# A change to a kernel

A Trainium2 kernel in Tile. Each change is traced through the code before it is run; then its result is given, and at the end why.

## The inputs

From the reference program:

~~~python
kernel_name = 'mk_adaln_ffn_d1_seqx_r4_cbbf86'
_drawn_inputs = setup_inputs
def setup_inputs(seed: int=0):
    np.random.seed(seed)
    _w = jnp.asarray
    def _rec_inputs():
        import jax
        import jax.numpy as jnp
        _rk = jax.random.key(seed)
        x = -7.109e-05 + 0.9999 * jax.random.normal(jax.random.fold_in(_rk, 1), (64, 64, 1024), jnp.float32)
        _lenS = 64 - jax.random.randint(jax.random.fold_in(_rk, 7), (64,), 0, max(1, 64 // 4) + 1, jnp.int32)
        _lenS2 = 64 - jax.random.randint(jax.random.fold_in(_rk, 8), (64,), 0, max(1, 64 // 4) + 1, jnp.int32)
        itok_B_0_15 = jax.random.randint(jax.random.fold_in(_rk, 11), (64,), 0, 16, jnp.int32)
        return (x, itok_B_0_15)
    x, itok_B_0_15 = _rec_inputs()
    def _L0_cond_setup():
        import jax, jax.numpy as jnp
        import numpy as np
        B, C, T = (64, 64, 1024)
        S, D = (16, 64)
        key = jax.random.key(seed)
        k1, k2, k3 = jax.random.split(key, 3)
        x = jax.random.normal(k1, (B, C, T), dtype=jnp.float32)
        condition = jax.random.randint(k2, (B,), 0, S, dtype=jnp.int64)
        bound = float(np.sqrt(6.0 / C))
        weights = jax.random.uniform(k3, (S, C, D), dtype=jnp.float32, minval=-bound, maxval=bound)
        return {'x': x, 'condition': condition, 'weights': weights}
    _L0_cond_all = _L0_cond_setup()
    _L0_cond_in = {k: v for k, v in _L0_cond_all.items() if k in ('weights',)}
    del _L0_cond_all
    def _L0_ffn_setup():
        import jax, jax.numpy as jnp
        import numpy as np
        NUM_EXPERTS = 4
        HIDDEN = 1024
        RANK = 8
        ALPHA = 8.0
        SCALE = ALPHA / RANK
        key = jax.random.key(seed)
        ks = jax.random.split(key, 6)
        B, T, H, E, R = (4, 1024, HIDDEN, NUM_EXPERTS, RANK)
        x = jax.random.normal(ks[0], (B, T, H), dtype=jnp.float32)
        W_up = jax.random.normal(ks[1], (H, H), dtype=jnp.float32) / np.sqrt(H)
        gate_w = jax.random.normal(ks[2], (E, H), dtype=jnp.float32) / np.sqrt(H)
        expert_bias = jnp.zeros((E,), dtype=jnp.float32)
        lora_A = jax.random.normal(ks[3], (E, R, H), dtype=jnp.float32) / np.sqrt(H)
        lora_B = jax.random.normal(ks[4], (E, H, R), dtype=jnp.float32) * 0.01
        return {'x': x, 'W_up': W_up, 'gate_w': gate_w, 'expert_bias': expert_bias, 'lora_A': lora_A, 'lora_B': lora_B}
    _L0_ffn_all = _L0_ffn_setup()
    _L0_ffn_in = {k: v for k, v in _L0_ffn_all.items() if k in ('W_up', 'gate_w', 'expert_bias', 'lora_A', 'lora_B')}
    del _L0_ffn_all
    return {'x': x, 'itok_B_0_15': itok_B_0_15, 'L0_cond_weights': _L0_cond_in['weights'], 'L0_ffn_W_up': _L0_ffn_in['W_up'], 'L0_ffn_gate_w': _L0_ffn_in['gate_w'], 'L0_ffn_expert_bias': _L0_ffn_in['expert_bias'], 'L0_ffn_lora_A': _L0_ffn_in['lora_A'], 'L0_ffn_lora_B': _L0_ffn_in['lora_B']}
def setup_inputs(seed=0):
    import zlib
    import numpy as np
    out = dict(_drawn_inputs(seed))
    spreads = {'L0_ffn_expert_bias': (0.0, 0.1)}
    factors = {}
    for name, (base, spread) in spreads.items():
        noise = np.random.default_rng([zlib.crc32(name.encode()), seed]).standard_normal(out[name].shape)
        drawn = base * np.exp(spread * noise) if base else spread * noise
        out[name] = jnp.asarray(drawn.astype(out[name].dtype))
    for name, factor in factors.items():
        out[name] = (out[name] * factor).astype(out[name].dtype)
    return out
~~~

## The kernel

This version passes the check below.

~~~python
from contextlib import ExitStack
import concourse.bass as bass
import concourse.tile as tile
from concourse import mybir
from concourse.masks import make_identity
from concourse._compat import with_exitstack
F32 = mybir.dt.float32
F32R = mybir.dt.float32r
BF16 = mybir.dt.bfloat16
I32 = mybir.dt.int32
ALU = mybir.AluOpType
AX = mybir.AxisListType
P = 128
KC = 8
E, R = 4, 8
ER = E * R
G = E + ER
WIDTHS = (354, 354, 352)
STARTS = (0, 354, 708)
NW = 1060
WARM = 32
GATE = (("lg", E), ("mx", 1), ("sc", E), ("m2", 1), ("zm", ER))
HALVES = (slice(0, 64), slice(64, 128))
BANKS = {"ups": 3, "dps": 2}
class InOrder:
    def __init__(self, tc, engine):
        self.tc, self.engine = tc, engine
    def __getattr__(self, name):
        fn = getattr(self.engine, name)
        return lambda *a, **k: self.tc.keep_in_program_order(fn(*a, **k))
@with_exitstack
def kernel_body(
    ctx: ExitStack,
    tc: tile.TileContext,
    x: bass.AP,
    xt: bass.AP,
    cond: bass.AP,
    cw: bass.AP,
    w: bass.AP,
    bias: bass.AP,
    lb: bass.AP,
    out: bass.AP,
):
    nc = tc.nc
    NP = x.shape[0]
    tensor, vector, scalar, pool = (
        InOrder(tc, e) for e in (nc.tensor, nc.vector, nc.scalar, nc.gpsimd)
    )
    cpool = ctx.enter_context(tc.tile_pool(name="const", bufs=1))
    stage = ctx.enter_context(tc.tile_pool(name="stage", bufs=6))
    xtp = ctx.enter_context(tc.tile_pool(name="xt", bufs=3))
    xsp = ctx.enter_context(tc.tile_pool(name="xsplit", bufs=3))
    xnp = ctx.enter_context(tc.tile_pool(name="xn", bufs=3))
    up = ctx.enter_context(tc.tile_pool(name="u", bufs=2))
    op = ctx.enter_context(tc.tile_pool(name="o", bufs=3))
    wsp = ctx.enter_context(tc.tile_pool(name="wsel", bufs=3))
    bdp = ctx.enter_context(tc.tile_pool(name="bd", bufs=3))
    sp = ctx.enter_context(tc.tile_pool(name="small", bufs=2))
    sidep = ctx.enter_context(tc.tile_pool(name="side", bufs=2))
    psum = ctx.enter_context(tc.tile_pool(name="ps", bufs=1, space=bass.MemoryType.PSUM))
    wh = [cpool.tile([P, KC, WIDTHS[j]], F32R, name=f"wh{j}") for j in range(3)]
    wl = [cpool.tile([P, KC, WIDTHS[j]], F32R, name=f"wl{j}") for j in range(3)]
    def split(hi, lo, src, engine=vector):
        scalar.copy(hi, src)
        engine.tensor_sub(lo, src, hi.bitcast(F32))
    ws, xts, xs, xns, ys, us, qs, zs, wsel, bd = ({} for _ in range(10))
    def load_x(i):
        t = xts[i] = xtp.tile([P, KC, P], F32, name="xt_sb")
        nc.sync.dma_start(t, xt[i])
    def split_x(i, k, engine=vector):
        if k.start == 0:
            xs[i] = [xsp.tile([P, KC, P], F32R, name=m) for m in ("xh", "xl")]
        h, lo = xs[i]
        split(h[:, k], lo[:, k], xts[i][:, k], engine)
    def load_xn(i):
        n = xnp.tile([P, KC * P], F32, name="xn")
        nc.sync.dma_start(n, x[i])
        xns[i] = n
    def load_w(j, k0, n=2):
        t = ws[j, k0] = stage.tile([P, 2, 354], F32, name="w_sb")[:, :n, : WIDTHS[j]]
        nc.sync.dma_start(t, w[j][:, k0 : k0 + n])
    def split_w(j, k0, n=2, engine=vector):
        split(wh[j][:, k0 : k0 + n], wl[j][:, k0 : k0 + n], ws.pop((j, k0)), engine)
    def main(pairs, j, hooks=(), names=("ups", "ups")):
        n = WIDTHS[j]
        ps = {i: psum.tile([P, 512], F32, name=m, bufs=BANKS[m]) for i, m in zip(pairs, names)}
        for k in range(KC):
            for i in pairs:
                h, lo = xs[i]
                o = ps[i][:, :n]
                tensor.matmul(o, h[:, k], wh[j][:, k], start=(k == 0), stop=False)
                tensor.matmul(o, h[:, k], wl[j][:, k], start=False, stop=False)
                tensor.matmul(o, lo[:, k], wh[j][:, k], start=False, stop=(k == KC - 1))
            for kk, fn in hooks:
                if kk == k:
                    fn()
        c = slice(STARTS[j], STARTS[j] + n)
        for i in pairs:
            if i == NP - 1 and j > 0:
                split(us[i][0][:, c], us[i][1][:, c], ps[i][:, :n])
                continue
            if j == 0:
                us[i] = [up.tile([P, NW], F32R, name=f"u{hf}") for hf in range(2)]
            for u, p in zip(us[i], HALVES):
                scalar.copy(u[p, c], ps[i][p, :n])
            for u, p, r in zip(us[i], HALVES, HALVES[::-1]):
                vector.tensor_sub(u[r, c], ps[i][p, :n], u[p, c].bitcast(F32))
    def load_cond(i):
        t = wsel[i] = wsp.tile([P, 2, 64], F32, name="wsel")
        for hf in range(2):
            pool.indirect_dma_start(
                out=t[:, hf],
                out_offset=None,
                in_=cw,
                in_offset=bass.IndirectOffsetOnAxis(ap=idx[:, 2 * i + hf : 2 * i + hf + 1], axis=0),
            )
    def split_cond(i):
        b = bd[i] = bdp.tile([P, 4, 64], F32R, name="bd")
        t = wsel.pop(i)
        split(b[:, 0:4:3], b[:, 1:3], t)
        if i == NP - 1:
            for hf, p in enumerate(HALVES):
                split(lastbd[p, 0, p], lastbd[p, 1, p], t[p, hf])
    def apply_cond(i, j):
        n = WIDTHS[j]
        c = slice(STARTS[j], STARTS[j] + n)
        s = slice(G if j == 0 else 0, n)
        d = slice(STARTS[j] + s.start - G, STARTS[j] + n - G)
        if j == 0:
            ys[i] = op.tile([P, KC * P], F32, name="y")
        side = sidep.tile([P, 354], F32, name="side")
        os_ = []
        for hf in range(2):
            o = psum.tile([P, 512], F32, name=f"o{hf}")
            b = bd[i][:, 2 * hf : 2 * hf + 2]
            tensor.matmul(o[:, :n], b, us[i][hf][:, c], start=True, stop=True)
            os_.append(o)
        o0, o1 = os_
        p0, p1 = HALVES
        scalar.copy(side[p0, :n], o0[p1, :n])
        vector.tensor_add(ys[i][p1, d], o1[p1, s], xns[i][p1, d])
        if j == 0:
            q = qs[i] = sp.tile([P, G], F32, name="q")
            vector.tensor_copy(q[p1], o1[p1, :G])
        scalar.copy(side[p1, :n], o1[p0, :n])
        vector.tensor_add(ys[i][p0, d], o0[p0, s], xns[i][p0, d])
        if j == 0:
            vector.tensor_copy(q[p0], o0[p0, :G])
            vector.tensor_add(q, q, side[:, :G])
        pool.tensor_add(ys[i][:, d], ys[i][:, d], side[:, s])
    def apply_whole(j):
        i, n = NP - 1, WIDTHS[j]
        h, lo = (u[:, STARTS[j] : STARTS[j] + n] for u in us[i])
        c = slice(STARTS[j] - G, STARTS[j] + n - G)
        o = psum.tile([P, 512], F32, name=f"o{j - 1}")[:, :n]
        tensor.matmul(o, lastbd[:, 0], h, start=True, stop=False)
        tensor.matmul(o, lastbd[:, 1], h, start=False, stop=False)
        tensor.matmul(o, lastbd[:, 0], lo, start=False, stop=True)
        vector.tensor_add(ys[i][:, c], o, xns[i][:, c])
        if j == 2:
            nc.sync.dma_start(out[i, :, c], ys[i][:, c])
    def gate(*pairs):
        t = {}
        for i in pairs:
            t[i] = {m: sp.tile([P, n], F32, name=m) for m, n in GATE}
            zs[i] = sp.tile([P, 3, ER], F32, name="z3")
        for i in pairs:
            vector.tensor_add(t[i]["lg"], qs[i][:, :E], bias_sb)
        for i in pairs:
            vector.reduce_max(t[i]["mx"], t[i]["lg"], AX.X)
        for i in pairs:
            vector.scalar_tensor_tensor(
                t[i]["sc"], t[i]["lg"], t[i]["mx"], rank, ALU.is_equal, ALU.mult
            )
        for i in pairs:
            vector.reduce_max(t[i]["m2"], t[i]["sc"], AX.X)
        for i in pairs:
            vector.scalar_tensor_tensor(
                t[i]["zm"].rearrange("p (e r) -> p e r", e=E),
                t[i]["sc"].unsqueeze(2).to_broadcast([P, E, R]),
                t[i]["m2"],
                qs.pop(i)[:, E:G].rearrange("p (e r) -> p e r", e=E),
                ALU.is_equal,
                ALU.mult,
            )
        for i in pairs:
            vector.tensor_copy(zs[i], t[i]["zm"].unsqueeze(1).to_broadcast([P, 3, ER]))
    def turn(i):
        zp = psum.tile([P, 512], F32, name="zps")
        tensor.transpose(zp[: 3 * ER, :P], zs[i].rearrange("p a b -> p (a b)"), ident)
        zt = zs[i] = sp.tile([3 * ER, P], F32R, name="zt", bufs=4)
        scalar.copy(zt, zp[: 3 * ER, :P])
        p = slice(2 * ER, 3 * ER)
        vector.tensor_sub(zt[p], zp[p, :P], zt[p].bitcast(F32))
    def delta(i, hf):
        o = psum.tile([P, 512], F32, name="dps", bufs=BANKS["dps"])
        d = slice(512 * hf, 512 * hf + 512)
        tensor.matmul(o, zs[i], b3[:, d], start=True, stop=True)
        y = ys[i]
        if i < NP - 1:
            vector.tensor_add(y[:, d], y[:, d], o)
            if hf == 1:
                nc.sync.dma_start(out[i], y)
            return
        n, m = xns[i], STARTS[2] - G - 512 * hf
        e = slice(d.start, d.start + min(m, 512))
        vector.tensor_add(y[:, e], y[:, e], o[:, : e.stop - e.start])
        if hf == 1:
            vector.tensor_add(n[:, e.stop :], n[:, e.stop :], o[:, m:])
            nc.sync.dma_start(out[i, :, : e.stop], y[:, : e.stop])
    warm = cpool.tile([P, P], BF16, name="warm")
    vector.memset(warm, 0.0)
    wps = psum.tile([P, 512], F32, name="zps")
    for a in range(WARM):
        tensor.matmul(wps[:, :128], warm, warm, start=True, stop=True)
    cond_sb = cpool.tile([P, 2 * NP], I32, name="cond_sb")
    x2 = cpool.tile([P, 2, KC, P], F32, name="x2")
    x2h = cpool.tile([P, 2, KC, P], F32R, name="x2h")
    x2l = cpool.tile([P, 2, KC, P], F32R, name="x2l")
    for k0, n in ((0, 1), (1, 1), (2, 2), (4, 2), (6, 2)):
        load_w(0, k0, n)
        split_w(0, k0, n)
        if k0 == 1:
            nc.sync.dma_start(cond_sb, cond.to_broadcast([P, 2 * NP]))
        k = slice(k0, k0 + n)
        nc.sync.dma_start(x2[:, :, k], xt[:2, :, k].rearrange("i p k r -> p i k r"))
        split(x2h[:, :, k], x2l[:, :, k], x2[:, :, k])
    for i in range(2):
        xs[i] = x2h[:, i], x2l[:, i]
    row = cpool.tile([P, 1], I32, name="row")
    for p in HALVES:
        pool.iota(row[p], pattern=[[0, 1]], base=0, channel_multiplier=1)
    rowf = cpool.tile([P, 1], F32, name="rowf")
    pool.tensor_copy(rowf, row)
    lastbd = cpool.tile([P, 2, P], F32R, name="lastbd")
    idx = cpool.tile([P, 2 * NP], I32, name="idx")
    pool.tensor_scalar(idx, cond_sb, 64.0, rowf, ALU.mult, ALU.add)
    for i in range(3):
        load_cond(i)
    ident = cpool.tile([P, P], F32, name="ident")
    make_identity(nc, ident)
    rank = cpool.tile([P, E], F32, name="rank")
    for e in range(E):
        pool.memset(rank[:, e : e + 1], float(E - e))
    bias_sb = cpool.tile([P, E], F32, name="bias_sb")
    pool.dma_start(bias_sb, bias.to_broadcast([P, E]))
    for k in range(0, KC, 2):
        load_w(1, k)
    load_w(2, 0)
    for i in range(2):
        load_xn(i)
    load_w(2, 2)
    halves = slice(0, KC // 2), slice(KC // 2, KC)
    def at(k, fn, *args):
        return k, lambda: fn(*args)
    main(
        (0, 1),
        0,
        (at(5, split_w, 1, 0), at(6, split_w, 1, 2), at(7, split_cond, 0), at(7, split_w, 1, 4)),
    )
    split_w(1, 6)
    for k in (4, 6):
        load_w(2, k)
    b3f = cpool.tile([3 * ER, KC * P], F32, name="b3f")
    for a in range(3):
        nc.sync.dma_start(b3f[ER * a : ER * a + ER], lb)
    b3 = cpool.tile([3 * ER, KC * P], F32R, name="b3")
    for i in range(2, 4):
        load_x(i)
    def split_b():
        scalar.copy(b3, b3f)
        p = slice(ER, 2 * ER)
        pool.tensor_sub(b3[p], b3f[p], b3[p].bitcast(F32))
    main(
        (0, 1),
        1,
        (
            at(1, split_w, 2, 0),
            at(2, split_cond, 1),
            at(4, apply_cond, 0, 0),
            at(5, split_w, 2, 2, 2, pool),
            at(6, apply_cond, 1, 0),
            at(7, split_w, 2, 4, 2, pool),
            at(7, split_w, 2, 6, 2, pool),
        ),
        ("ups", "dps"),
    )
    for p, q in zip(HALVES, HALVES[::-1]):
        pool.memset(lastbd[p, :, q].bitcast(F32), 0.0)
    main(
        (0, 1),
        2,
        (
            at(3, apply_cond, 0, 1),
            at(3, gate, 0, 1),
            at(4, split_x, 2, halves[0]),
            at(5, split_x, 2, halves[1]),
            at(6, apply_cond, 1, 1),
        ),
    )
    load_cond(3)
    main(
        (2,),
        0,
        (
            at(0, turn, 0),
            at(1, split_cond, 2),
            at(5, apply_cond, 0, 2),
            at(5, split_x, 3, halves[0]),
        ),
    )
    for i in range(2, NP):
        last = i == NP - 1
        if i > 2:
            h = [at(2, turn, i - 1)]
            if last:
                h += [at(5, delta, i - 1, 0), at(6, apply_cond, i - 1, 2)]
            else:
                h += [
                    at(3, split_x, i + 1, halves[0]),
                    at(5 if i > 3 else 6, apply_cond, i - 1, 2),
                    at(7, delta, i - 1, 0),
                ]
            if i == 3:
                h += [at(1, delta, 0, 1)]
            main((i,), 0, h)
        load_xn(i)
        if i + 2 < NP:
            load_x(i + 2)
            load_cond(i + 2)
        if last:
            h = [at(3, delta, i - 1, 1), at(4, apply_cond, i, 0), at(6, gate, i)]
        elif i == 2:
            h = [
                at(1, turn, 1),
                at(2, apply_cond, 1, 2),
                at(4, split_x, 3, halves[1]),
                at(5, split_b),
                at(7, apply_cond, 2, 0),
            ]
        else:
            h = [
                at(3, split_x, i + 1, halves[1]),
                at(5, apply_cond, i, 0),
                at(7, delta, i - 1, 1),
            ]
            if i == 3:
                h += [at(2, delta, 1, 0)]
        main((i,), 1, h)
        if last:
            h = [at(3, turn, i), at(3, apply_whole, 1), at(5, delta, i, 0), at(6, delta, i, 1)]
        else:
            h = [at(0, gate, i), at(3, split_cond, i + 1), at(5 if i > 2 else 7, apply_cond, i, 1)]
            if i == 2:
                h += [at(7, delta, 0, 0)]
            if i == 3:
                h += [at(6, delta, 1, 1)]
        main((i,), 2, h)
    apply_whole(2)
_OUTS = [((64, 64, 1024), 'float32')]
def kernel(**inputs):
    import numpy as _np
    import concourse.bacc as _bacc
    import concourse.tile as _tile
    from concourse import mybir as _mybir
    from concourse.bass_utils import run_bass_kernel_spmd as _run
    a = {n: _np.asarray(v) for n, v in inputs.items()}
    NP = 32
    x = a["x"].reshape(NP, P, KC * P)
    xt = x.reshape(NP, P, KC, P).transpose(0, 3, 2, 1)
    w = _np.concatenate(
        [a["L0_ffn_gate_w"], a["L0_ffn_lora_A"].reshape(ER, KC * P), a["L0_ffn_W_up"]]
    )
    w = w.T.reshape(KC, P, NW).transpose(1, 0, 2)
    arrays = {
        "x": x,
        "xt": xt,
        "cond": a["itok_B_0_15"].reshape(1, 2 * NP),
        "cw": a["L0_cond_weights"].reshape(16 * 64, 64),
        **{f"w{j}": w[:, :, STARTS[j] : STARTS[j] + WIDTHS[j]] for j in range(3)},
        "bias": a["L0_ffn_expert_bias"].reshape(1, E),
        "lb": a["L0_ffn_lora_B"].transpose(0, 2, 1).reshape(ER, KC * P),
    }
    arrays = {f"in_{n}_dram": _np.ascontiguousarray(v) for n, v in arrays.items()}
    nc = _bacc.Bacc("TRN2", target_bir_lowering=False, num_devices=1)
    args = {
        n: nc.dram_tensor(n, v.shape, _mybir.dt.from_np(v.dtype), kind="ExternalInput").ap()
        for n, v in arrays.items()
    }
    g = lambda n: args[f"in_{n}_dram"]
    y = nc.dram_tensor("out_0_dram", (NP, P, KC * P), F32, kind="ExternalOutput").ap()
    with _tile.TileContext(nc) as tc:
        kernel_body(
            tc, g("x"), g("xt"), g("cond"), g("cw"), [g("w0"), g("w1"), g("w2")], g("bias"), g("lb"), y
        )
    r = _run(nc, [arrays], core_ids=[0])
    return r.results[0]["out_0_dram"].reshape(64, 64, 1024)
~~~

## The check

Each version is built for the chip and then run in the instruction-level simulator with its race detector on. The run must end, and the outputs must be finite and agree with the reference within bounds. A version can fail by a data race, a semaphore race, a deadlock, NaN or inf, wrong values, a read of memory that it has not written, or a refusal by the build. The simulator fills memory that was never written with NaN and refuses most reads of bytes that still belong to an earlier tile. Tile gives a tile its slot at its first write; tiles of one tag take their slots in the order in which the code first writes them, while other ready work may be reordered; a deadlock over slots is found when the kernel is built. The race detector takes semaphore waits and drains, with what follows from them, as order. Queue order serves between TensorE's matmuls and transposes, except in the row-tile case below; on another engine it does not order a compute instruction's write after an earlier compute instruction's read, whatever the distance. It also counts as data races, when nothing orders them, two engines on one PSUM bank and 32-partition quadrant, reads included; two matmuls from different row tiles of one tiling mode into one bank and quadrant; and two Pool instructions in which different Q7 cores both read or both write the same 16 partitions, the cores being counted from each operand's start partition. A wait on an engine's compute instruction covers its earlier compute instructions. Most reads of SBUF or PSUM bytes last written under another tensor's name are refused, padding included.

## Change 1, to the kernel above

~~~diff
--- before.py
+++ after.py
@@ -12,16 +12,19 @@
 AX = mybir.AxisListType
 P = 128
 KC = 8
+KH = KC // 2
+H = KC * P
 E, R = 4, 8
 ER = E * R
 G = E + ER
-WIDTHS = (354, 354, 352)
-STARTS = (0, 354, 708)
-NW = 1060
+NW = G + H
+NB = NW // 2
+CUT = 264
+LEFT = 512 - CUT
+COLS = ((0, 354), (354, 354), (708, 352))
 WARM = 32
 GATE = (("lg", E), ("mx", 1), ("sc", E), ("m2", 1), ("zm", ER))
 HALVES = (slice(0, 64), slice(64, 128))
-BANKS = {"ups": 3, "dps": 2}
 class InOrder:
     def __init__(self, tc, engine):
         self.tc, self.engine = tc, engine
@@ -43,320 +46,382 @@
 ):
     nc = tc.nc
     NP = x.shape[0]
+    NG = NP // 2
     tensor, vector, scalar, pool = (
         InOrder(tc, e) for e in (nc.tensor, nc.vector, nc.scalar, nc.gpsimd)
     )
     cpool = ctx.enter_context(tc.tile_pool(name="const", bufs=1))
-    stage = ctx.enter_context(tc.tile_pool(name="stage", bufs=6))
-    xtp = ctx.enter_context(tc.tile_pool(name="xt", bufs=3))
-    xsp = ctx.enter_context(tc.tile_pool(name="xsplit", bufs=3))
-    xnp = ctx.enter_context(tc.tile_pool(name="xn", bufs=3))
+    xp = ctx.enter_context(tc.tile_pool(name="xhalf", bufs=6))
+    ap = ctx.enter_context(tc.tile_pool(name="a", bufs=4))
+    tp = ctx.enter_context(tc.tile_pool(name="t", bufs=10))
     up = ctx.enter_context(tc.tile_pool(name="u", bufs=2))
-    op = ctx.enter_context(tc.tile_pool(name="o", bufs=3))
+    yp = ctx.enter_context(tc.tile_pool(name="y", bufs=3))
     wsp = ctx.enter_context(tc.tile_pool(name="wsel", bufs=3))
-    bdp = ctx.enter_context(tc.tile_pool(name="bd", bufs=3))
     sp = ctx.enter_context(tc.tile_pool(name="small", bufs=2))
-    sidep = ctx.enter_context(tc.tile_pool(name="side", bufs=2))
     psum = ctx.enter_context(tc.tile_pool(name="ps", bufs=1, space=bass.MemoryType.PSUM))
-    wh = [cpool.tile([P, KC, WIDTHS[j]], F32R, name=f"wh{j}") for j in range(3)]
-    wl = [cpool.tile([P, KC, WIDTHS[j]], F32R, name=f"wl{j}") for j in range(3)]
-    def split(hi, lo, src, engine=vector):
-        scalar.copy(hi, src)
-        engine.tensor_sub(lo, src, hi.bitcast(F32))
-    ws, xts, xs, xns, ys, us, qs, zs, wsel, bd = ({} for _ in range(10))
-    def load_x(i):
-        t = xts[i] = xtp.tile([P, KC, P], F32, name="xt_sb")
-        nc.sync.dma_start(t, xt[i])
-    def split_x(i, k, engine=vector):
+    BLOCKS = ("B11", "B21", "T1", "B22", "T2", "T3", "T4")
+    wh = {b: cpool.tile([P, KH, NB], F32R, name=f"h{b}") for b in BLOCKS}
+    wl = {b: cpool.tile([P, KH, NB], F32R, name=f"l{b}") for b in BLOCKS}
+    raw, As, us, ys, wsel, zs, os_, ts = ({} for _ in range(8))
+    def temp(name):
+        return tp.tile([P, NB], F32, name=name, tag="t")
+    def load_half(i, hf):
+        t = raw[i, hf] = xp.tile([P, KH, P], F32, name="xh", tag="xh")
+        nc.sync.dma_start(t, xt[i][:, KH * hf : KH * hf + KH])
+    def sums(g, name):
+        a, b = 2 * g, 2 * g + 1
+        t = tp.tile([P, KH, P], F32, name=name, tag="t")
+        f, one, two = {
+            "S1": (pool.tensor_add, (b, 0), (b, 1)),
+            "S2": (pool.tensor_sub, (g, "S1"), (a, 0)),
+            "S3": (pool.tensor_sub, (a, 0), (b, 0)),
+            "S4": (pool.tensor_sub, (a, 1), (g, "S2")),
+        }[name]
+        f(t, raw[one], raw[two])
+        raw[g, name] = t
+    def source(g, name):
+        return {
+            "A11": (2 * g, 0),
+            "A12": (2 * g, 1),
+            "A21": (2 * g + 1, 0),
+            "A22": (2 * g + 1, 1),
+        }.get(name, (g, name))
+    def split_a(g, name, k=slice(0, KH)):
         if k.start == 0:
-            xs[i] = [xsp.tile([P, KC, P], F32R, name=m) for m in ("xh", "xl")]
-        h, lo = xs[i]
-        split(h[:, k], lo[:, k], xts[i][:, k], engine)
-    def load_xn(i):
-        n = xnp.tile([P, KC * P], F32, name="xn")
-        nc.sync.dma_start(n, x[i])
-        xns[i] = n
-    def load_w(j, k0, n=2):
-        t = ws[j, k0] = stage.tile([P, 2, 354], F32, name="w_sb")[:, :n, : WIDTHS[j]]
-        nc.sync.dma_start(t, w[j][:, k0 : k0 + n])
-    def split_w(j, k0, n=2, engine=vector):
-        split(wh[j][:, k0 : k0 + n], wl[j][:, k0 : k0 + n], ws.pop((j, k0)), engine)
-    def main(pairs, j, hooks=(), names=("ups", "ups")):
-        n = WIDTHS[j]
-        ps = {i: psum.tile([P, 512], F32, name=m, bufs=BANKS[m]) for i, m in zip(pairs, names)}
-        for k in range(KC):
-            for i in pairs:
-                h, lo = xs[i]
-                o = ps[i][:, :n]
-                tensor.matmul(o, h[:, k], wh[j][:, k], start=(k == 0), stop=False)
-                tensor.matmul(o, h[:, k], wl[j][:, k], start=False, stop=False)
-                tensor.matmul(o, lo[:, k], wh[j][:, k], start=False, stop=(k == KC - 1))
-            for kk, fn in hooks:
+            As[g, name] = [ap.tile([P, KH, P], F32R, name=m, tag=m) for m in ("ah", "al")]
+        h, lo = As[g, name]
+        src = raw[source(g, name)]
+        scalar.copy(h[:, k], src[:, k])
+        vector.tensor_sub(lo[:, k], src[:, k], h[:, k].bitcast(F32))
+    def load_b(q, k):
+        t = raw[q, k] = temp("wraw")
+        i, j = int(q[1]) - 1, int(q[2]) - 1
+        nc.sync.dma_start(t, w[j][:, KH * i + k])
+    def split_b(q, k):
+        scalar.copy(wh[q][:, k], raw[q, k])
+        vector.tensor_sub(wl[q][:, k], raw[q, k], wh[q][:, k].bitcast(F32))
+    def sum_b(q, k, engine=pool):
+        t = raw[q, k] = temp(q)
+        f, one, two = {
+            "T1": (engine.tensor_sub, "B12", "B11"),
+            "T3": (engine.tensor_sub, "B22", "B12"),
+            "T2": (engine.tensor_add, "T3", "B11"),
+            "T4": (engine.tensor_sub, "B21", "T2"),
+        }[q]
+        f(t, raw[one, k], raw[two, k])
+    def chain():
+        return psum.tile([P, 1024], F32, name="c", tag="c", bufs=3)
+    def product(c, g, a, b, first, hooks):
+        h, lo = As[g, a]
+        for k in range(KH):
+            for o, n in ((c[:, LEFT:512], slice(0, CUT)), (c[:, 512 : LEFT + NB], slice(CUT, NB))):
+                for m, (l, r) in enumerate(((h, wh[b]), (h, wl[b]), (lo, wh[b]))):
+                    tensor.matmul(
+                        o,
+                        l[:, k],
+                        r[:, k, n],
+                        start=first and k == 0 and m == 0,
+                        stop=k == KH - 1 and m == 2,
+                        skip_group_check=True,
+                    )
+            for kk, fn, *args in hooks:
                 if kk == k:
-                    fn()
-        c = slice(STARTS[j], STARTS[j] + n)
-        for i in pairs:
-            if i == NP - 1 and j > 0:
-                split(us[i][0][:, c], us[i][1][:, c], ps[i][:, :n])
-                continue
-            if j == 0:
-                us[i] = [up.tile([P, NW], F32R, name=f"u{hf}") for hf in range(2)]
-            for u, p in zip(us[i], HALVES):
-                scalar.copy(u[p, c], ps[i][p, :n])
-            for u, p, r in zip(us[i], HALVES, HALVES[::-1]):
-                vector.tensor_sub(u[r, c], ps[i][p, :n], u[p, c].bitcast(F32))
+                    fn(*args)
+    def body(c):
+        return c[:, LEFT : LEFT + NB]
+    def u_tiles(i):
+        if i not in us:
+            us[i] = [up.tile([P, NW], F32R, name=m, tag=m) for m in ("uh", "ul")]
+        return us[i]
+    def u_split(i, hf, src, engine):
+        n = slice(NB * hf, NB * hf + NB)
+        h, lo = u_tiles(i)
+        scalar.copy(h[:, n], src)
+        engine.tensor_sub(lo[:, n], src, h[:, n].bitcast(F32))
+    def u_of(i, hf, c):
+        u_split(i, hf, body(c), vector)
+    def u_sum(i, hf, c, t):
+        s = temp("usum")
+        vector.tensor_add(s, body(c), t)
+        u_split(i, hf, s, pool)
+    def keep(key, c):
+        t = ts[key] = temp("t")
+        scalar.copy(t, body(c))
+    def keep_sum(key, c, t):
+        s = ts[key] = temp("t")
+        vector.tensor_add(s, body(c), ts[t])
+    def load_y(i):
+        ys[i] = yp.tile([P, H], F32, name="y", tag="y")
+        nc.sync.dma_start(ys[i], x[i])
     def load_cond(i):
-        t = wsel[i] = wsp.tile([P, 2, 64], F32, name="wsel")
-        for hf in range(2):
-            pool.indirect_dma_start(
-                out=t[:, hf],
-                out_offset=None,
-                in_=cw,
-                in_offset=bass.IndirectOffsetOnAxis(ap=idx[:, 2 * i + hf : 2 * i + hf + 1], axis=0),
+        t = wsel[i] = wsp.tile([P, 64], F32, name="wsel")
+        pool.indirect_dma_start(
+            out=t,
+            out_offset=None,
+            in_=cw,
+            in_offset=bass.IndirectOffsetOnAxis(ap=idx[:, i : i + 1], axis=0),
+        )
+    def split_cond(i):
+        b, t = bd[i % len(bd)], wsel.pop(i)
+        for p in HALVES:
+            scalar.copy(b[p, 0, p], t[p])
+            vector.tensor_sub(b[p, 1, p], t[p], b[p, 0, p].bitcast(F32))
+    def place():
+        return psum.tile([P, 512], F32, name="o", tag="o", bufs=2)
+    def apply(i, j):
+        c0, n = COLS[j]
+        c = slice(c0, c0 + n)
+        b = bd[i % len(bd)]
+        uh, ul = us[i]
+        o = os_[i, j] = place()
+        for m, (l, r) in enumerate(((b[:, 0], uh), (b[:, 1], uh), (b[:, 0], ul))):
+            tensor.matmul(
+                o[:, :n], l, r[:, c], start=m == 0, stop=m == 2, skip_group_check=True
             )
-    def split_cond(i):
-        b = bd[i] = bdp.tile([P, 4, 64], F32R, name="bd")
-        t = wsel.pop(i)
-        split(b[:, 0:4:3], b[:, 1:3], t)
-        if i == NP - 1:
-            for hf, p in enumerate(HALVES):
-                split(lastbd[p, 0, p], lastbd[p, 1, p], t[p, hf])
-    def apply_cond(i, j):
-        n = WIDTHS[j]
-        c = slice(STARTS[j], STARTS[j] + n)
-        s = slice(G if j == 0 else 0, n)
-        d = slice(STARTS[j] + s.start - G, STARTS[j] + n - G)
-        if j == 0:
-            ys[i] = op.tile([P, KC * P], F32, name="y")
-        side = sidep.tile([P, 354], F32, name="side")
-        os_ = []
-        for hf in range(2):
-            o = psum.tile([P, 512], F32, name=f"o{hf}")
-            b = bd[i][:, 2 * hf : 2 * hf + 2]
-            tensor.matmul(o[:, :n], b, us[i][hf][:, c], start=True, stop=True)
-            os_.append(o)
-        o0, o1 = os_
-        p0, p1 = HALVES
-        scalar.copy(side[p0, :n], o0[p1, :n])
-        vector.tensor_add(ys[i][p1, d], o1[p1, s], xns[i][p1, d])
-        if j == 0:
-            q = qs[i] = sp.tile([P, G], F32, name="q")
-            vector.tensor_copy(q[p1], o1[p1, :G])
-        scalar.copy(side[p1, :n], o1[p0, :n])
-        vector.tensor_add(ys[i][p0, d], o0[p0, s], xns[i][p0, d])
-        if j == 0:
-            vector.tensor_copy(q[p0], o0[p0, :G])
-            vector.tensor_add(q, q, side[:, :G])
-        pool.tensor_add(ys[i][:, d], ys[i][:, d], side[:, s])
-    def apply_whole(j):
-        i, n = NP - 1, WIDTHS[j]
-        h, lo = (u[:, STARTS[j] : STARTS[j] + n] for u in us[i])
-        c = slice(STARTS[j] - G, STARTS[j] + n - G)
-        o = psum.tile([P, 512], F32, name=f"o{j - 1}")[:, :n]
-        tensor.matmul(o, lastbd[:, 0], h, start=True, stop=False)
-        tensor.matmul(o, lastbd[:, 1], h, start=False, stop=False)
-        tensor.matmul(o, lastbd[:, 0], lo, start=False, stop=True)
-        vector.tensor_add(ys[i][:, c], o, xns[i][:, c])
-        if j == 2:
-            nc.sync.dma_start(out[i, :, c], ys[i][:, c])
-    def gate(*pairs):
-        t = {}
-        for i in pairs:
-            t[i] = {m: sp.tile([P, n], F32, name=m) for m, n in GATE}
-            zs[i] = sp.tile([P, 3, ER], F32, name="z3")
-        for i in pairs:
-            vector.tensor_add(t[i]["lg"], qs[i][:, :E], bias_sb)
-        for i in pairs:
-            vector.reduce_max(t[i]["mx"], t[i]["lg"], AX.X)
-        for i in pairs:
-            vector.scalar_tensor_tensor(
-                t[i]["sc"], t[i]["lg"], t[i]["mx"], rank, ALU.is_equal, ALU.mult
-            )
-        for i in pairs:
-            vector.reduce_max(t[i]["m2"], t[i]["sc"], AX.X)
-        for i in pairs:
-            vector.scalar_tensor_tensor(
-                t[i]["zm"].rearrange("p (e r) -> p e r", e=E),
-                t[i]["sc"].unsqueeze(2).to_broadcast([P, E, R]),
-                t[i]["m2"],
-                qs.pop(i)[:, E:G].rearrange("p (e r) -> p e r", e=E),
-                ALU.is_equal,
-                ALU.mult,
-            )
-        for i in pairs:
-            vector.tensor_copy(zs[i], t[i]["zm"].unsqueeze(1).to_broadcast([P, 3, ER]))
+    def ycols(j):
+        c0, n = COLS[j]
+        s = G if j == 0 else 0
+        return slice(s, n), slice(c0 + s - G, c0 + n - G)
+    def gate(i):
+        q = os_[i, 0]
+        t = {m: sp.tile([P, n], F32, name=m) for m, n in GATE}
+        zs[i] = sp.tile([P, 3, ER], F32, name="z3")
+        vector.tensor_add(t["lg"], q[:, :E], bias_sb)
+        vector.reduce_max(t["mx"], t["lg"], AX.X)
+        vector.scalar_tensor_tensor(t["sc"], t["lg"], t["mx"], rank, ALU.is_equal, ALU.mult)
+        vector.reduce_max(t["m2"], t["sc"], AX.X)
+        vector.scalar_tensor_tensor(
+            t["zm"].rearrange("p (e r) -> p e r", e=E),
+            t["sc"].unsqueeze(2).to_broadcast([P, E, R]),
+            t["m2"],
+            q[:, E:G].rearrange("p (e r) -> p e r", e=E),
+            ALU.is_equal,
+            ALU.mult,
+        )
+        vector.tensor_copy(zs[i], t["zm"].unsqueeze(1).to_broadcast([P, 3, ER]))
     def turn(i):
-        zp = psum.tile([P, 512], F32, name="zps")
+        zp = place()
         tensor.transpose(zp[: 3 * ER, :P], zs[i].rearrange("p a b -> p (a b)"), ident)
-        zt = zs[i] = sp.tile([3 * ER, P], F32R, name="zt", bufs=4)
+        zt = zs[i] = sp.tile([3 * ER, P], F32R, name="zt")
         scalar.copy(zt, zp[: 3 * ER, :P])
         p = slice(2 * ER, 3 * ER)
         vector.tensor_sub(zt[p], zp[p, :P], zt[p].bitcast(F32))
-    def delta(i, hf):
-        o = psum.tile([P, 512], F32, name="dps", bufs=BANKS["dps"])
-        d = slice(512 * hf, 512 * hf + 512)
-        tensor.matmul(o, zs[i], b3[:, d], start=True, stop=True)
-        y = ys[i]
-        if i < NP - 1:
-            vector.tensor_add(y[:, d], y[:, d], o)
-            if hf == 1:
-                nc.sync.dma_start(out[i], y)
-            return
-        n, m = xns[i], STARTS[2] - G - 512 * hf
-        e = slice(d.start, d.start + min(m, 512))
-        vector.tensor_add(y[:, e], y[:, e], o[:, : e.stop - e.start])
-        if hf == 1:
-            vector.tensor_add(n[:, e.stop :], n[:, e.stop :], o[:, m:])
-            nc.sync.dma_start(out[i, :, : e.stop], y[:, : e.stop])
+    def delta(i, j):
+        s, d = ycols(j)
+        tensor.matmul(
+            os_[i, j][:, s], zs[i], b3[:, d], start=False, stop=True, skip_group_check=True
+        )
+    def evict(i, j):
+        s, d = ycols(j)
+        vector.tensor_add(ys[i][:, d], os_.pop((i, j))[:, s], ys[i][:, d])
+    def finish(i, j):
+        apply(i, j)
+        delta(i, j)
+        evict(i, j)
+    def store(i):
+        nc.sync.dma_start(out[i], ys.pop(i))
     warm = cpool.tile([P, P], BF16, name="warm")
     vector.memset(warm, 0.0)
-    wps = psum.tile([P, 512], F32, name="zps")
+    wps = place()
     for a in range(WARM):
-        tensor.matmul(wps[:, :128], warm, warm, start=True, stop=True)
-    cond_sb = cpool.tile([P, 2 * NP], I32, name="cond_sb")
-    x2 = cpool.tile([P, 2, KC, P], F32, name="x2")
-    x2h = cpool.tile([P, 2, KC, P], F32R, name="x2h")
-    x2l = cpool.tile([P, 2, KC, P], F32R, name="x2l")
-    for k0, n in ((0, 1), (1, 1), (2, 2), (4, 2), (6, 2)):
-        load_w(0, k0, n)
-        split_w(0, k0, n)
-        if k0 == 1:
-            nc.sync.dma_start(cond_sb, cond.to_broadcast([P, 2 * NP]))
-        k = slice(k0, k0 + n)
-        nc.sync.dma_start(x2[:, :, k], xt[:2, :, k].rearrange("i p k r -> p i k r"))
-        split(x2h[:, :, k], x2l[:, :, k], x2[:, :, k])
+        tensor.matmul(wps[:, :P], warm, warm, start=True, stop=True)
     for i in range(2):
-        xs[i] = x2h[:, i], x2l[:, i]
+        raw[i, 0] = xp.tile([P, KH, P], F32, name="xh", tag="xh")
+    for k in range(KH):
+        load_b("B11", k)
+        for i in range(2):
+            nc.sync.dma_start(raw[i, 0][:, k], xt[i][:, k])
+        split_b("B11", k)
+        split_a(0, "A11", slice(k, k + 1))
+        split_a(0, "A21", slice(k, k + 1))
+    cond_sb = cpool.tile([P, NP], I32, name="cond_sb")
+    for hf, p in enumerate(HALVES):
+        nc.sync.dma_start(cond_sb[p], cond[hf : hf + 1].to_broadcast([64, NP]))
     row = cpool.tile([P, 1], I32, name="row")
     for p in HALVES:
         pool.iota(row[p], pattern=[[0, 1]], base=0, channel_multiplier=1)
     rowf = cpool.tile([P, 1], F32, name="rowf")
     pool.tensor_copy(rowf, row)
-    lastbd = cpool.tile([P, 2, P], F32R, name="lastbd")
-    idx = cpool.tile([P, 2 * NP], I32, name="idx")
-    pool.tensor_scalar(idx, cond_sb, 64.0, rowf, ALU.mult, ALU.add)
-    for i in range(3):
-        load_cond(i)
     ident = cpool.tile([P, P], F32, name="ident")
     make_identity(nc, ident)
+    bd = [cpool.tile([P, 2, P], F32R, name=f"bd{n}") for n in range(4)]
+    for b in bd:
+        pool.memset(b.bitcast(F32), 0.0)
     rank = cpool.tile([P, E], F32, name="rank")
     for e in range(E):
         pool.memset(rank[:, e : e + 1], float(E - e))
     bias_sb = cpool.tile([P, E], F32, name="bias_sb")
     pool.dma_start(bias_sb, bias.to_broadcast([P, E]))
-    for k in range(0, KC, 2):
-        load_w(1, k)
-    load_w(2, 0)
+    idx = cpool.tile([P, NP], I32, name="idx")
+    pool.tensor_scalar(idx, cond_sb, 64.0, rowf, ALU.mult, ALU.add)
     for i in range(2):
-        load_xn(i)
-    load_w(2, 2)
-    halves = slice(0, KC // 2), slice(KC // 2, KC)
-    def at(k, fn, *args):
-        return k, lambda: fn(*args)
-    main(
-        (0, 1),
-        0,
-        (at(5, split_w, 1, 0), at(6, split_w, 1, 2), at(7, split_cond, 0), at(7, split_w, 1, 4)),
-    )
-    split_w(1, 6)
-    for k in (4, 6):
-        load_w(2, k)
-    b3f = cpool.tile([3 * ER, KC * P], F32, name="b3f")
-    for a in range(3):
-        nc.sync.dma_start(b3f[ER * a : ER * a + ER], lb)
-    b3 = cpool.tile([3 * ER, KC * P], F32R, name="b3")
-    for i in range(2, 4):
-        load_x(i)
-    def split_b():
+        load_cond(i)
+    for i in range(2):
+        load_half(i, 1)
+    for k in range(KH):
+        load_b("B21", k)
+    def first_t1(k):
+        sum_b("T1", k, vector)
+        split_b("T1", k)
+        load_b("B22", k)
+    def load_b3():
+        b3f = yp.tile([3 * ER, H], F32, name="b3f", tag="y")
+        for a in range(3):
+            nc.sync.dma_start(b3f[ER * a : ER * a + ER], lb)
         scalar.copy(b3, b3f)
         p = slice(ER, 2 * ER)
         pool.tensor_sub(b3[p], b3f[p], b3[p].bitcast(F32))
-    main(
-        (0, 1),
-        1,
-        (
-            at(1, split_w, 2, 0),
-            at(2, split_cond, 1),
-            at(4, apply_cond, 0, 0),
-            at(5, split_w, 2, 2, 2, pool),
-            at(6, apply_cond, 1, 0),
-            at(7, split_w, 2, 4, 2, pool),
-            at(7, split_w, 2, 6, 2, pool),
-        ),
-        ("ups", "dps"),
-    )
-    for p, q in zip(HALVES, HALVES[::-1]):
-        pool.memset(lastbd[p, :, q].bitcast(F32), 0.0)
-    main(
-        (0, 1),
-        2,
-        (
-            at(3, apply_cond, 0, 1),
-            at(3, gate, 0, 1),
-            at(4, split_x, 2, halves[0]),
-            at(5, split_x, 2, halves[1]),
-            at(6, apply_cond, 1, 1),
-        ),
-    )
+    b3 = cpool.tile([3 * ER, H], F32R, name="b3")
+    def load_more(k):
+        for q in ("B22", "B12", "B11", "B21"):
+            load_b(q, k)
+    def more_b(k):
+        sum_b("T3", k)
+        sum_b("T2", k)
+        sum_b("T4", k)
+        for q in ("T2", "T3", "T4"):
+            split_b(q, k)
+    c1, c2 = chain(), chain()
+    product(c1, 0, "A11", "B11", True, [(0, split_b, "B21", 0), (2, split_a, 0, "A12"), (3, split_b, "B21", 1)])
+    keep("t1", c1)
+    for k in range(KH):
+        load_b("B12", k)
+    product(c2, 0, "A21", "B11", True, [(0, split_b, "B21", 2), (1, split_b, "B21", 3), (2, split_a, 0, "A22"), (3, first_t1, 0)])
+    keep("tq", c2)
+    product(c1, 0, "A12", "B21", False, [(0, first_t1, 1), (2, first_t1, 2), (3, split_cond, 0)])
+    u_of(0, 0, c1)
+    for i in (3, 2):
+        for hf in range(2):
+            load_half(i, hf)
+    product(c2, 0, "A22", "B21", False, [(0, first_t1, 3), (1, split_b, "B22", 0), (2, split_b, "B22", 1), (3, apply, 0, 0)])
+    u_of(1, 0, c2)
+    load_y(0)
+    c3 = chain()
+    product(c3, 0, "A11", "T1", True, [(0, gate, 0), (1, split_b, "B22", 2), (2, split_b, "B22", 3), (3, split_cond, 1)])
+    load_b3()
+    load_y(1)
+    load_more(0)
+    load_cond(2)
+    product(c3, 0, "A12", "B22", False, [(0, turn, 0), (1, apply, 1, 0), (1, sums, 1, "S1"), (1, sums, 1, "S2"), (2, more_b, 0)])
+    u_sum(0, 1, c3, ts["t1"])
+    load_more(1)
     load_cond(3)
-    main(
-        (2,),
-        0,
-        (
-            at(0, turn, 0),
-            at(1, split_cond, 2),
-            at(5, apply_cond, 0, 2),
-            at(5, split_x, 3, halves[0]),
-        ),
-    )
-    for i in range(2, NP):
-        last = i == NP - 1
-        if i > 2:
-            h = [at(2, turn, i - 1)]
-            if last:
-                h += [at(5, delta, i - 1, 0), at(6, apply_cond, i - 1, 2)]
-            else:
-                h += [
-                    at(3, split_x, i + 1, halves[0]),
-                    at(5 if i > 3 else 6, apply_cond, i - 1, 2),
-                    at(7, delta, i - 1, 0),
-                ]
-            if i == 3:
-                h += [at(1, delta, 0, 1)]
-            main((i,), 0, h)
-        load_xn(i)
-        if i + 2 < NP:
-            load_x(i + 2)
-            load_cond(i + 2)
+    c1 = chain()
+    product(c1, 0, "A21", "T1", True, [(0, delta, 0, 0), (0, evict, 0, 0), (0, gate, 1), (1, more_b, 1)])
+    load_more(2)
+    product(c1, 0, "A22", "B22", False, [(0, turn, 1), (1, finish, 0, 1), (1, finish, 0, 2), (1, store, 0), (2, more_b, 2), (3, split_a, 1, "A11"), (3, delta, 1, 0), (3, evict, 1, 0)])
+    u_sum(1, 1, c1, ts["tq"])
+    load_more(3)
+    def steps(g):
+        a, b = 2 * g, 2 * g + 1
+        last = g == NG - 1
+        first = g == 1
+        nxt = not last
+        h = [[] for _ in range(7)]
+        pa, pb = a - 2, a - 1
+        def at(s, k, fn, *args):
+            h[s].append((k, fn, *args))
+        c = {}
+        cp = chains.get(g - 1)
+        if first:
+            at(0, 0, more_b, 3)
+            at(0, 1, split_a, g, "S2")
+            at(0, 2, split_a, g, "S1")
+            at(0, 3, finish, pb, 1)
+            at(1, 0, finish, pb, 2)
+            at(1, 0, store, pb)
+            at(1, 2, sums, g, "S3")
+            at(1, 2, sums, g, "S4")
+        else:
+            at(0, 0, split_a, g, "S1")
+            at(0, 0, lambda: u_sum(pb, 0, cp["c2"], ts["t1"]))
+            at(0, 1, turn, pa)
+            at(0, 3, delta, pa, 0)
+            at(1, 0, evict, pa, 0)
+            at(1, 1, finish, pa, 1)
+            at(1, 3, finish, pa, 2)
+            at(1, 3, store, pa)
+            at(2, 0, split_cond, pb)
+            at(2, 1, apply, pb, 0)
+            at(2, 2, gate, pb)
+            at(3, 1, turn, pb)
+            at(3, 3, delta, pb, 0)
+            at(3, 3, evict, pb, 0)
+            at(4, 1, finish, pb, 1)
+            at(4, 2, finish, pb, 2)
+            at(4, 2, store, pb)
+        at(1, 0, lambda: keep("t1", c["c1"]))
+        if not last:
+            order = [("c1", "A11", "B11"), ("c2", "S2", "T2"), ("c3", "S1", "T1"), ("c1", "A12", "B21"), ("c2", "S3", "T3"), ("c3", "S4", "B22"), ("c2", "A22", "T4")]
+            at(1, 1, split_a, g, "A12")
+            at(2, 0, lambda: keep_sum("t6", c["c2"], "t1"))
+            at(2, 1, split_a, g, "S3")
+            at(3, 0, lambda: keep_sum("t5", c["c3"], "t1"))
+            at(3, 1, split_a, g, "S4")
+            at(4, 0, lambda: u_of(a, 0, c["c1"]))
+            at(4, 1, split_a, g, "A22")
+            at(5, 0, lambda: u_sum(b, 1, c["c2"], ts["t5"]))
+            at(5, 0, split_cond, a)
+            at(5, 2, apply, a, 0)
+            at(6, 0, lambda: u_sum(a, 1, c["c3"], ts["t6"]))
+            at(6, 1, gate, a)
+            at(0, 3, load_half, b + 2, 0)
+            at(0, 3, load_half, b + 2, 1)
+            at(1, 3, load_half, a + 2, 0)
+            at(1, 3, load_half, a + 2, 1)
+            at(2, 1, load_cond, a + 2)
+            at(2, 1, load_cond, b + 2)
+            at(3, 1, sums, g + 1, "S1")
+            at(3, 2, sums, g + 1, "S2")
+            at(5, 1, split_a, g + 1, "A11")
+            at(5, 3, sums, g + 1, "S3")
+            at(6, 2, split_a, g + 1, "S2")
+            at(6, 3, sums, g + 1, "S4")
+        else:
+            order = [("c1", "A11", "B11"), ("c2", "S2", "T2"), ("c1", "A12", "B21"), ("c2", "S3", "T3"), ("c3", "S1", "T1"), ("c2", "A22", "T4"), ("c3", "S4", "B22")]
+            at(0, 1, split_a, g, "A12")
+            at(1, 1, split_a, g, "S3")
+            at(2, 0, lambda: keep_sum("t6", c["c2"], "t1"))
+            at(3, 0, lambda: u_of(a, 0, c["c1"]))
+            at(2, 2, split_a, g, "A22")
+            at(3, 2, split_a, g, "S4")
+            at(4, 0, lambda: keep_sum("t7", c["c2"], "t1"))
+            at(4, 0, split_cond, a)
+            at(4, 0, split_cond, b)
+            at(4, 3, apply, a, 0)
+            at(5, 0, lambda: u_sum(b, 1, c["c3"], ts["t7"]))
+            at(5, 0, gate, a)
+            at(5, 2, turn, a)
+            at(5, 3, delta, a, 0)
+            at(5, 3, evict, a, 0)
+            at(6, 0, lambda: u_sum(b, 0, c["c2"], ts["t1"]))
+            at(6, 3, apply, b, 0)
+        at(3, 2, load_y, a)
+        at(5, 2, load_y, b)
+        if not last:
+            pass
+        chains[g] = c
+        seen = set()
+        for s, (n, l, r) in enumerate(order):
+            if n not in seen:
+                c[n] = chain()
+            product(c[n], g, l, r, n not in seen, h[s])
+            seen.add(n)
         if last:
-            h = [at(3, delta, i - 1, 1), at(4, apply_cond, i, 0), at(6, gate, i)]
-        elif i == 2:
-            h = [
-                at(1, turn, 1),
-                at(2, apply_cond, 1, 2),
-                at(4, split_x, 3, halves[1]),
-                at(5, split_b),
-                at(7, apply_cond, 2, 0),
-            ]
-        else:
-            h = [
-                at(3, split_x, i + 1, halves[1]),
-                at(5, apply_cond, i, 0),
-                at(7, delta, i - 1, 1),
-            ]
-            if i == 3:
-                h += [at(2, delta, 1, 0)]
-        main((i,), 1, h)
-        if last:
-            h = [at(3, turn, i), at(3, apply_whole, 1), at(5, delta, i, 0), at(6, delta, i, 1)]
-        else:
-            h = [at(0, gate, i), at(3, split_cond, i + 1), at(5 if i > 2 else 7, apply_cond, i, 1)]
-            if i == 2:
-                h += [at(7, delta, 0, 0)]
-            if i == 3:
-                h += [at(6, delta, 1, 1)]
-        main((i,), 2, h)
-    apply_whole(2)
+            u_sum(a, 1, c["c3"], ts["t6"])
+            gate(b)
+            finish(a, 1)
+            turn(b)
+            delta(b, 0)
+            evict(b, 0)
+            finish(b, 1)
+            finish(a, 2)
+            store(a)
+            finish(b, 2)
+            store(b)
+    chains = {}
+    for g in range(1, NG):
+        steps(g)
 _OUTS = [((64, 64, 1024), 'float32')]
 def kernel(**inputs):
     import numpy as _np
@@ -375,9 +440,9 @@
     arrays = {
         "x": x,
         "xt": xt,
-        "cond": a["itok_B_0_15"].reshape(1, 2 * NP),
+        "cond": a["itok_B_0_15"].reshape(NP, 2).T,
         "cw": a["L0_cond_weights"].reshape(16 * 64, 64),
-        **{f"w{j}": w[:, :, STARTS[j] : STARTS[j] + WIDTHS[j]] for j in range(3)},
+        **{f"w{j}": w[:, :, NB * j : NB * j + NB] for j in range(2)},
         "bias": a["L0_ffn_expert_bias"].reshape(1, E),
         "lb": a["L0_ffn_lora_B"].transpose(0, 2, 1).reshape(ER, KC * P),
     }
@@ -391,7 +456,7 @@
     y = nc.dram_tensor("out_0_dram", (NP, P, KC * P), F32, kind="ExternalOutput").ap()
     with _tile.TileContext(nc) as tc:
         kernel_body(
-            tc, g("x"), g("xt"), g("cond"), g("cw"), [g("w0"), g("w1"), g("w2")], g("bias"), g("lb"), y
+            tc, g("x"), g("xt"), g("cond"), g("cw"), [g("w0"), g("w1")], g("bias"), g("lb"), y
         )
     r = _run(nc, [arrays], core_ids=[0])
     return r.results[0]["out_0_dram"].reshape(64, 64, 1024)
~~~

### Trace

1. The diff, in order.
- Constants: `KH`=4, `NB`=530, `CUT`=264, `LEFT`=248, `COLS`; `BANKS` is removed.
- Pools: `xh` has 6 slots, `ah`/`al` 4, `t` 10, `uh`/`ul` 2, `y` 3 and `wsel` 3. There are seven weight blocks, each in `wh` and `wl`.
- `sums`, `sum_b`, `product`, `keep`, `keep_sum`, `u_sum`: a 2×2 block scheme with seven products on PSUM tag `c` ([P,1024], 3 slots).
- `load_cond` becomes one gather per pair on the `InOrder` Pool queue. `split_cond` writes the block-diagonal `bd[i % 4]`.
- `apply`, `turn` and `delta` share PSUM tag `o` (2 slots). `delta` accumulates with `start=False`.
- Prologue and `steps(g)` give a new hook schedule.
- Host: `cond` becomes [2,32] and `w` is cut into two 530-column halves.

2. Space. PSUM takes 3×2 + 2 = 8 banks.
SBUF in bytes per partition, padded to 32: weights 14×8480 = 118720, `xh` 12288, `a` 16384, `t` 10×2144 = 21440, `u` 4×4256 = 17024, `y` 12288, `wsel` 768, small 2×1152 = 2304, other constants 9344.
The sum is 210560 against about 212992 usable. It fits by roughly 2.4 KiB. The body of `make_identity` is not printed.

3. Algebra. Write M1=A11·B11, M6=S2·T2, M5=S1·T1, M2=A12·B21, M7=S3·T3, M3=S4·B22. `T4` is `B21 - T2`, so its product is added.
- `u_of(a,0)` = M1+M2.
- `u_sum(b,1)` = M6+M7+`t5` (M5+M1).
- `u_sum(a,1)` = M5+M3+`t6` (M1+M6).
- `u_sum(pb,0)` at hook (0,0) reads the old `t1`, because `keep("t1")` comes at (1,0).

These are the four Winograd results. The last group reaches the same ones through `t7`. Pair 0 has A11·T1 + A12·B22 + `t1` = A11·B12 + A12·B22.

4. Written-bits. `c[:, 248:512]` and `c[:, 512:778]` lie in different banks, and each gets `start` at `first and k == 0 and m == 0`. The Trainium skill (PSUM — Partial Sum Buffer) states that the last-matmul flag leaves the bits set and that a synchronised read in mid-group is allowed. Later products therefore add. `delta` adds onto columns that `apply` wrote in the same tile. `turn` uses the other `o` slot, a separate bank.

5. Engines. Pool reads only SBUF: `sums`, `sum_b`, and `u_split(..., s, pool)` on the SBUF `usum`. `u_of` reads PSUM on VectorE. `u_sum`, `keep_sum` and `evict` each have one PSUM input. In `split_cond` both inputs start on the same half. All operands are legal.

6. Tag `t`, prologue. B11×4, B21×4, `t1` and B12,0 fill 10 slots. B12,1..3 take the slots of B21,0..2 after their splits. T1,0 takes the slot of B21,3. Each `first_t1` frees three tiles and adds one B22. The peak in `more_b(0)` is `t1`, `tq`, four loads, S1, S2 and T3, which is 9. The count holds.

7. Other tags.
- `ah`: group 0 holds four tiles; `split_a(1,"A11")` comes after A11·T1. In the last group S3 at (1,1) takes the slot of A11, A22 that of S2, and S4 that of A12.
- `xh`: at g=1 (0,3) four tiles plus two make 6; (1,2) frees three before the loads at (1,3).
- `c`: each new chain follows the last reader of an older one.
- `o`: one held `apply` plus one passing tile at most.
- `u`: `us[4]` at (4,0) follows `finish(2,2)` at (1,3).
- `y`: y4 at (3,2) follows `store(2)`.

Every one of these finds its slot.

8. Tag `wsel`, 3 slots. Is a fourth tile wanted?
- Tiles 0 and 1 are split in the prologue.
- `load_cond(2)` and `load_cond(3)` follow.
- Tile 2 is read by `at(5, 0, split_cond, a)` in g=1.
- Tile 3 is read by `at(2, 0, split_cond, pb)` in g=2.
- At g=1 hook (2,1) come `load_cond, a + 2` and `load_cond, b + 2`, tiles 4 and 5.

Tile 4 takes the third slot. Tile 5 has none until `split_cond(2)` has run both its `scalar.copy` and its `vector.tensor_sub`. The gather is `pool.indirect_dma_start`, issued through `InOrder`, so later Pool instructions are kept behind it.

9. What stands behind it on Pool? `at(3, 1, sums, g + 1, "S1")` and `at(3, 2, sums, g + 1, "S2")` do. Both are Pool writes into fresh tiles of `tag="t"`.

Can `split_cond(2)` still run? Its data inputs are ready. But hook (5,0) lists `u_sum(b, 1, ...)` before `split_cond, a`, and `u_sum` opens with `s = temp("usum")` and `vector.tensor_add(s, body(c), t)`. That is the first write of the next `t` tile after S2. Tiles of one tag are first written in code order, so this add cannot precede the S1 and S2 writes. VectorE is in program order, so the subtraction in `split_cond(2)` cannot precede the add.

The chain is:
- `load_cond(5)` needs the slot of tile 2.
- That slot needs the `vector.tensor_sub` of `split_cond(2)`.
- That subtraction follows the `usum` add on VectorE.
- The add follows the S2 write by tag order.
- The S2 write follows `load_cond(5)` on Pool.

The chain is a cycle.

10. Does any line break it? Tile 3 is released later still, in g=2, and tile 4 at (5,0) of g=2, so no other slot comes free. The same shape recurs for g=2..14: tiles a, b and a+2 are live when b+2 is loaded. The last group loads none. The body of `keep_in_program_order` is not printed; the cycle rests on its name and on its use around every `pool` and `vector` call.

11. Remaining places.
- `cond_sb[p]` takes row `hf` of `cond`, so the upper half indexes batch 2i+1, which matches the diagonal blocks of `bd`.
- The off-diagonal blocks are zeroed by the memset before the first `split_cond`.
- `b3` is written in `load_b3()` before `delta(0,0)`.
- `finish(i,1)` covers columns 354:708 and follows both halves of `us[i]` in every group.
- `ys[i]` is loaded before its first `evict`.
- The extra fp32 sums add rounding of a few units in the last place, which matters only at a near-tie of the gate.

12. Weighing. The arithmetic, the accumulation flags and the first writes trace correctly. The slot cycle of step 9 follows from the stated ordering rules on every schedule and is met when the kernel is built, before anything runs. The thin SBUF margin is a lesser, possible refusal, and wrong values could show only later. The forecast is a deadlock over the `wsel` slots at `load_cond(5)` in group 1.

Verdict before the run: it deadlocks (chance of passing: 22 in 100).

### Result

The version deadlocked.

~~~text
DeadlockException: Deadlock detected!
Tile wsel_793 (needed by I-796, InstDMACopy from kernel.py::33) is waiting for a slot of tag 'wsel' (without tag= or offset=, a tile's tag is its name) of pool 'wsel' (bufs=3); all of that tag's slots are held by wsel_469, wsel_534, wsel_789.
Tile y_1244 (needed by I-1245, InstDMACopy from kernel.py::155) is waiting for a slot of tag 'y' (without tag= or offset=, a tile's tag is its name) of pool 'y' (bufs=3); all of that tag's slots are held by y_1153, y_837, y_913.
Tile xh_1057 (needed by I-1058, InstDMACopy from kernel.py::70) is waiting for a slot of tag 'xh' (without tag= or offset=, a tile's tag is its name) of pool 'xhalf' (bufs=6); all of that tag's slots are held by xh_1008, xh_1010, xh_720, xh_722, xh_766, xh_768.
If the tiles on a line above must be live at the same time, raise bufs= for their tag or give some of them another tag.
  line 457, in kernel: with _tile.TileContext(nc) as tc:
~~~

## Trying a fix

Step 9 found this fault. `wsel_793` is likely tile 5, wanted by DMA `I-796`, and `wsel_469`, `wsel_534`, `wsel_789` likely tiles 2, 3 and 4, filling `bufs=3`. The `y_1244` and `xh_1057` lines are later loads stalled behind it. A fourth slot removes the wait and keeps the hook order.

~~~diff
--- before.py
+++ after.py
@@ -57,5 +57,5 @@
     up = ctx.enter_context(tc.tile_pool(name="u", bufs=2))
     yp = ctx.enter_context(tc.tile_pool(name="y", bufs=3))
-    wsp = ctx.enter_context(tc.tile_pool(name="wsel", bufs=3))
+    wsp = ctx.enter_context(tc.tile_pool(name="wsel", bufs=4))
     sp = ctx.enter_context(tc.tile_pool(name="small", bufs=2))
     psum = ctx.enter_context(tc.tile_pool(name="ps", bufs=1, space=bass.MemoryType.PSUM))
~~~

Four slots hold tiles a, b, a+2 and b+2. From group 2 on, `split_cond(pb)` at (2,0) precedes the loads at (2,1), so four suffice. The `y` and `xh` counts also close in code order. The slot adds 256 bytes, bringing the estimate to 210816 of about 212,800. The remaining risk is a value fault or race the failed build hid, or a gate choice changed by the rounding of the block sums. A pass is likely. Chance of passing: 83 in 100.

The patched version passed the check.

The run confirms that, with four `wsel` slots, the program builds and agrees with the reference in the simulator; the patched version was not run on a chip. It does not test the reading of the tile numbers, marked likely in the try, nor the unprinted body of `keep_in_program_order`. The patch cures the fault and gives up 256 bytes per partition. Issuing `load_cond, b + 2` after `split_cond, a` at (5,0) would be another place.

## Why change 1 failed

The deciding rule is Tile's: a slot is given at the first write, and tiles of one tag are first written in code order. A load left waiting on the Pool queue can therefore hold back a VectorE instruction through tag `t`, although the two share no data.

In the earlier kernel at most three `wsel` tiles were live, because each load from tile 3 on followed the split that freed a slot.

On a chip. The build stops while the instructions are being ordered, so no program exists and nothing reaches a chip.

The trace in hindsight. Steps 8 and 9 decided it and hold. One line of step 7 is false though its conclusion holds: in the prologue `apply, 1, 0` comes before `evict, 0, 0`, so two `apply` tiles are held in tag `o` at once, not one plus a passing tile; the two slots still suffice.

Steps 9 and 10 rested on the unprinted body of `keep_in_program_order`, as the trace said. The message confirms the `wsel` wait but does not print the closing edge. The space doubt of step 2 is settled: the patched version, 256 bytes larger, builds. Its build also bears out that the slots of steps 6 and 7 suffice, and its pass, in the simulator only, that the accumulation flags of step 4 work and that the rounding of step 11 stays within bounds.

To carry over. When a schedule change moves prefetches earlier or issues them in pairs, count the live tiles of each tag at every load against `bufs`. If a load must wait, follow what stands behind it on its in-order queue, tag write order included, to see whether the instruction that frees the slot depends on it.
